# A change to a kernel

A Trainium2 kernel in raw Bass. Each change is traced through the code before it is run; then its result is given, and at the end why.

## The inputs

From the reference program:

~~~python
kernel_name = 'mk_conv_preact_d2_conv_nchw128_r2_3a5c0e'
~~~

The reference program's inputs, by name, type and shape:

~~~text
x: float32 [8, 64, 80, 80]
L0_conv_w_off: float32 [18, 64, 3, 3]
L0_conv_b_off: float32 [18]
L0_conv_w_conv: float32 [64, 64, 3, 3]
L0_conv_b_conv: float32 [64]
L1_conv_gamma: float32 [64]
L1_conv_beta: float32 [64]
L1_conv_w1: float32 [128, 64]
L1_conv_b1: float32 [128]
L1_conv_w2: float32 [64, 128]
L1_conv_b2: float32 [64]
~~~

## The kernel

This version passes the check below. Parts that the changes do not touch are left out, as marked.

~~~python
import itertools
from contextlib import ExitStack
import numpy as np
import concourse.bass as bass
from concourse import mybir
F32 = mybir.dt.float32
BF16 = mybir.dt.bfloat16
F16 = mybir.dt.float16
I32 = mybir.dt.int32
ALU = mybir.AluOpType
ACT = mybir.ActivationFunctionType
AX = mybir.AxisListType
N_IMG, C, H, W = 8, 64, 80, 80
PAIRS = N_IMG // 2
PX = H * W
P = 2 * C
# ... lines 17 to 19 left out
WP = W + 2
HP = H + 2
BAND = 8
BANDS = H // BAND
LAST = PAIRS * BANDS
BPX = BAND * W
TILES = BPX // 128
# ... lines 27 to 32 left out
IMG_ENTRIES = W + PX
X0 = W + 1
# ... lines 35 to 38 left out
AHEAD = 64
# ... lines 40 to 42 left out
PIECE = PX // PIECES
PART = 4
LN_SHIFT = 2.0 ** 30
XBUFS = PAIRS
RING = 3
HALF_NT = NT // 2
ZRING = 3
# ... lines 50 to 57 left out
def constants():
# ... lines 59 to 65 left out
    for j in range(4):
        for dy in range(3):
            for part in (0, C):
                sel[part + PART * (3 * j + dy):part + PART * (3 * j + dy) + 3, dy, j] = 1.0
# ... lines 70 to 89 left out
    put("order", h[:, None] * SPR + np.arange(SPR))
    j = np.arange(GEN)
    put("lower", np.tile((j[None, :] < j[:, None]).reshape(1, -1) * 1.0, (P, 1)))
    return c
class Chain:
    def __init__(self, eng, sem):
        self.eng, self.sem, self.n = eng, sem, 0
    def link(self, ins):
        ins.then_inc(self.sem, 1)
        self.n += 1
        self.eng.wait_ge(self.sem, self.n)
A_LEAD, D_LAG = 12, 14
NORM_IN = A_LEAD + 1
NORM_X1 = BANDS + 2
STAT_SLOTS = (-17, -16, -15, -15)
# ... lines 105 to 112 stand in the diff
    q, rest = divmod(s - offset, BANDS)
    return q if rest == 0 and 0 <= q < PAIRS else None
def program(nc, x_d, w_off_d, b_off_d, w_conv_d, b_conv_d, gamma_d, beta_d, w1_d, b1_d, w2_d, b2_d, const_d, tables, sums, kmap_d, out_d):
    with ExitStack() as ctx:
        def sb(name, shape, dt=F32):
            return ctx.enter_context(nc.sbuf_tensor(name, shape, dt))
        def sem(name):
            return ctx.enter_context(nc.semaphore(name))
        cst = sb("cst", [P, N_CONST])
        def const(name, rows=P):
            a, b = _COLS[name]
            return cst[0:rows, a:b]
        off_lhs = sb("off_lhs", [P, P])
        selz_h = sb("selz_h", [P, 12], F16)
        b_off_raw = sb("b_off_raw", [P, 2 * TAPS])
        conv_lhs = sb("conv_lhs", [P, 2, TAPS, C], F16)
        conv_scale = sb("conv_scale", [P, 4])
        ident_h = sb("ident_h", [P, P], F16)
# ... lines 131 to 138 left out
        xb = [sb(f"xb{k}", [P, X0 + PX + 2 * W]) for k in range(XBUFS)]
# ... lines 140 to 145 left out
        zband = sb("zband", [P, 2, BAND, WP], F16)
        zmoved = sb("zmoved", [P, (ZRING * BAND + 2) * W], F16)
        zeros_h = sb("zeros_h", [P, W], F16)
# ... lines 149 to 152 left out
        wsplit = sb("wsplit", [P, TILES, 2, 2, C], F16)
        wring = sb("wring", [P, 2, RING * BAND + 2, WP], F16)
        xd = sb("xd", [P, 42, 42])
        up = sb("up", [P, BAND, 42])
        hsum = up[:].rearrange("p h w -> p (h w)")[:, 0:BAND * (W // 2)]
        s_band = sb("s_band", [P, BPX], BF16)
        q_band = sb("q_band", [P, BPX], BF16)
        raw = xb[PAIRS - 1]
        at = 0
        w_off_raw = raw[:, at:at + 2 * TAPS * TAPS]
        at += 2 * TAPS * TAPS
        conv_raw = raw[:, at:at + C * TAPS]
        at += C * TAPS
        conv_dup = raw[0:C, at:at + 2 * C * TAPS]
        at += 2 * C * TAPS
# ... lines 168 to 173 stand in the diff
        svs = sb("svs", [P, 2, 28])
        sa = sb("sa", [P, 24])
        b1_gain = sb("b1_gain", [P, 2, 2])
        pos = sb("pos", [P, HALF_NT * 2, 2])
        cell = sb("cell", [P, HALF_NT * 2, 2])
        tent = sb("tent", [P, 2, HALF_NT * 2, 2])
        ent = sb("ent", [P, HALF_NT * 2])
        kmap_px = sb("kmap_px", [H, W, 2])
        kmap = kmap_px[:].rearrange("p w i -> p i w")
        counts_b = sb("counts_b", [P, 2])
        seg = sb("seg", [H, 7, SPR])
        segi = sb("segi", [H, 2, 2, SPR])
        place = sb("place", [H, 2, SPR], F16)
        inside = sb("inside", [P, 4, SLOTS])
        mm = sb("mm", [H, 12])
# ... lines 189 to 195 left out
        hot = prod[0:H].rearrange("p j w -> p (j w)").bitcast(F16)[:, 0:SPR * NSEG].rearrange("p (s n) -> p s n", n=NSEG)
# ... lines 197 to 212 left out
        def windows(dy):
            return bass.AP(patch[:].tensor, patch[:, 0, dy, 0:1].offset,
# ... lines 215 to 217 left out
        def band_of(buf, b):
            return buf[:, X0 + b * BPX:X0 + (b + 1) * BPX]
        def chunk_of(buf, b, k):
            return buf[:, X0 + (2 * b + k) * CPX:X0 + (2 * b + k + 1) * CPX]
        ps = ctx.enter_context(nc.psum_tensor("ps", [P, 8, 512], F32))
        flat = ps[:, :, :].rearrange("p b n -> p (b n)")
        TURN, CONV, TWO, FFN, SMALL = 0, 2, 4, 6, 7
        c_in = sem("c_in"); w_in = sem("w_in")
        setup_dve = sem("setup_dve"); setup_pe = sem("setup_pe"); ready = sem("ready")
        pool_zero = sem("pool_zero"); table_zero = sem("table_zero")
# ... lines 228 to 233 left out
        z_ps = sem("z_ps"); z_high = sem("z_high"); z_sb = sem("z_sb")
        t_ps = sem("t_ps"); tok_ok = sem("tok_ok")
        tok_out = [sem(f"tok_out{k}") for k in range(2)]
        z_shift = [sem(f"z_shift{k}") for k in range(2)]
        off_ps = sem("off_ps"); pos_ok = sem("pos_ok"); idx_ok = sem("idx_ok")
# ... lines 239 to 257 left out
        def _(sp):
            sp.dma_start(cst[:, :], const_d).then_inc(c_in, 16)
            def load_x(q):
                for k in range(PIECES):
                    sp.dma_start(xb[q % XBUFS][:, X0 + k * PIECE:X0 + (k + 1) * PIECE], x_d[q][:, k * PIECE:(k + 1) * PIECE])\
                      .then_inc(x_in[q % XBUFS][k], 16)
            load_x(0)
            for half in range(2):
                sp.dma_start(w_off_raw[half * C:(half + 1) * C, :].rearrange("c (o t) -> c o t", t=TAPS),
                             w_off_d.rearrange("o c a b -> c o (a b)")).then_inc(w_in, 16)
                sp.dma_start(conv_raw[half * C:(half + 1) * C, :],
                             w_conv_d.rearrange("o c a b -> o (c a b)")).then_inc(w_in, 16)
                sp.dma_start(w1_raw[:, half, :], w1_d).then_inc(w_in, 16)
                for k, v in enumerate((b_conv_d, gamma_d, beta_d, None, b2_d)):
                    if v is not None:
                        sp.dma_start(vec[half * C:(half + 1) * C, k:k + 1],
                                     v.rearrange("(c a) -> c a", a=1)).then_inc(w_in, 16)
# ... lines 275 to 281 stand in the diff
                    sp.dma_start(tables[q][a:a + W, 0:C], zero_rows[:, :]).then_inc(table_zero, 16)
                    sp.dma_start(tables[q][a + PX:a + PX + W, C:2 * C], zero_rows[:, :]).then_inc(table_zero, 16)
            def store_tokens(i):
                q, b = divmod(i, BANDS)
                sp.wait_ge(tok_ok, AHEAD + i + 1)
                for im in range(2):
                    for dy in range(2):
                        first = im * IMG_ENTRIES + W - dy * W + b * BPX
                        sp.dma_start(tables[q][first:first + BPX, dy * C:(dy + 1) * C].rearrange("(t p) c -> p t c", p=P),
                                     tok[:, i % 2, :, im, :]).then_inc(tok_out[i % 2], 16)
# ... lines 292 to 297 stand in the diff
                if b % ZRING == ZRING - 1:
                    copies.append((0, BAND - 1, 1))
                sp.wait_ge(z_sb, AHEAD + i + 1)
                sp.wait_ge(off_ps, AHEAD + (i if b == 0 else i - 1))
                for to, first, rows in copies:
                    for dx in range(3):
                        sp.dma_start(zmoved[dx:P - 16:PART, to * W:(to + rows) * W].rearrange("p (h w) -> p h w", w=W),
                                     zband[dx:P - 16:PART, u, first:first + rows, dx:dx + W]).then_inc(z_shift[u], 16)
                if b == 0:
                    sp.dma_start(zmoved[0:P - 16, 0:W], zeros_h[0:P - 16, :]).then_inc(z_shift[u], 16)
                if b == BANDS - 1:
                    sp.dma_start(zmoved[0:P - 16, (at + BAND) * W:(at + BAND + 1) * W], zeros_h[0:P - 16, :]).then_inc(z_shift[u], 16)
            def store_sums(i):
                q, b = divmod(i, BANDS)
                sp.wait_ge(m_sb, AHEAD + 2 * i + 2)
                if b == 0 and q:
                    sp.wait_ge(maps_in, 16 * 4 * q)
                for k in (2, 1, 0):
                    sp.dma_start(sums[k][:, b * BPX:(b + 1) * BPX], m_band[32 * k:32 * k + 2, :]).then_inc(m_out, 16)
            def store_y(i):
                q, b = divmod(i, BANDS)
                u = i % 2
                sp.wait_ge(y_ok, AHEAD + 2 * i + 2)
                sp.dma_start(out_d[q][:, b * BPX:(b + 1) * BPX], e_band[:, u]).then_inc(y_out[u], 16)
            def load_maps(q):
                sp.wait_ge(m_out, AHEAD + 16 * 3 * BANDS * (q + 1))
                for kind in range(3):
                    sp.dma_start(maps[:, kind], sums[kind].rearrange("i (h w) -> h i w", w=W)).then_inc(maps_in, 16)
                sp.dma_start(below[0:H - 1], sums[1][:, W:PX].rearrange("i (h w) -> h i w", w=W)).then_inc(maps_in, 16)
            def store_counts(q):
                sp.wait_ge(kmap_ok, q + 1)
                sp.dma_start(kmap_d.rearrange("(h w) i -> h (w i)", w=W), kmap_px[:].rearrange("p w i -> p (w i)")).then_inc(kmap_out, 16)
            def special(q):
                sp.wait_ge(lst_ok, q + 1)
                runs_here = sp.value_load(runs[0:1, 0:1], min_val=1, max_val=NSEG // SLOTS)
                before = sp.value_load(runs[0:1, 1:2], min_val=0, max_val=NSEG // SLOTS * PAIRS)
                sp.wait_ge(kmap_out, 16 * (q + 1))
                with sp.Fori(0, runs_here) as i:
                    for slot in range(SLOTS):
                        px = sp.value_load(lst[0:1, bass.ds(i * SLOTS + slot, 1)], min_val=0, max_val=PX - SEG)
                        if slot == 0:
                            sp.wait_ge(r_done, AHEAD + before + i)
                        sp.dma_start(counts_b[slot * SEG:(slot + 1) * SEG, :], kmap_d[bass.ds(px, SEG), :]).then_inc(counts_in, 16)
            for s in range(FIRST_SLOT, END_SLOT):
                a, m = inside_all(s + A_LEAD), inside_all(s - D_LAG)
                if s == -10:
                    load_x(1)
                if s == 0:
# ... lines 346 to 364 stand in the diff
        @block.gpsimd
        def _(pool):
            for counter in (d_ok, z_ps, t_ps, wtok_ok, z_sb, z_high, tok_ok, w_sb, w_ps, x1_ok, m_ps, m_sb, feat_ok, h_sb, f_ps, y_ok, e_ok,
                            r_done, conv_ps, off_ps, *tok_out, m_out, *z_shift, *y_out):
                pool.sem_inc(counter, AHEAD)
            nc.gpsimd.memset(zero_rows[:, :], 0.0).then_inc(pool_zero, 1)
# ... lines 371 to 381 stand in the diff
            for n in range(LAST):
                q, b, u = n // BANDS, n % BANDS, n % 2
                if b == 0:
                    for k in range(2):
                        pool.wait_ge(tok_out[k], AHEAD + 16 * 4 * pair_rows(q, k))
                if b % 5 == 0:
                    pool.wait_ge(idx_ok, 2 * q + b // 5 + 1)
                pool.wait_ge(wtok_ok, AHEAD + n - 1)
                for t in range(TILES):
                    for im in range(2):
                        pool.indirect_dma_start(gat[:, u, t, im, :], None, tables[q][:, :],
                                                bass.IndirectOffsetOnAxis(ap=idx_i[:, b * TILES + t, im:im + 1], axis=0))\
                            .then_inc(gat_in[u], 16)
        @block.scalar
        def _(act):
# ... lines 397 to 403 stand in the diff
                nc.scalar.activation(dst, mid, ACT.Exp, scale=-0.5).then_inc(taken, 1)
            def normalised(i):
                q, b = divmod(i, BANDS)
                act.wait_ge(norm_a, q + 1)
                act.wait_ge(z_ps, AHEAD + i)
                act.wait_ge(t_ps, AHEAD + i)
                nc.scalar.activation(g_band[:, :], band_of(xb[q], b), ACT.Identity,
                                     bias=sa[:, 8:9], scale=sa[:, 7:8]).then_inc(g_ok, 1)
            def tokens(i):
                act.wait_ge(t_ps, AHEAD + i + 1)
                act.wait_ge(tok_out[i % 2], AHEAD + 16 * 4 * (i // 2))
                nc.scalar.activation(tok[:, i % 2].rearrange("p t i c -> p (t i c)"), flat[:, TURN * 512:TURN * 512 + BPX],
                                     ACT.Copy).then_inc(tok_ok, 1)
            def partial_sums(i):
                act.wait_ge(z_ps, AHEAD + i + 1)
                act.wait_ge(z_shift[i % 2], AHEAD + 16 * shifts_before(i, i % 2))
                act.wait_ge(z_sb, AHEAD + i)
                nc.scalar.activation(zband[:, i % 2, :, 1:1 + W], ps[:, TWO:TWO + 2, 0:CPX].rearrange("p k (r w) -> p k r w", w=W),
                                     ACT.Copy).then_inc(z_high, 1)
            def high_part(n):
                u = n % 2
                act.wait_ge(corners_ok, n + 1)
                act.wait_ge(w_ps, AHEAD + n)
                nc.scalar.activation(wsplit[:, :, :, 0, :].rearrange("p t i c -> p (t i) c"),
                                     gat[:, u].rearrange("p t i (k c) -> p (t i) k c", k=2)[:, :, 0, 0:C],
# ... lines 429 to 434 stand in the diff
                image = flat[:, TURN * 512:TURN * 512 + BPX].bitcast(F16).rearrange("p (i h w) -> p i h w", i=2, w=W)
                if n % RING == 0 and b > 0:
                    nc.scalar.activation(wring[:, :, 0, 1:1 + W], wring[:, :, RING * BAND, 1:1 + W], ACT.Copy)
                    nc.scalar.activation(wring[:, :, RING * BAND + 1, 1:1 + W], image[:, :, 0, :], ACT.Copy)
                nc.scalar.activation(wring[:, :, at:at + BAND, 1:1 + W], image, ACT.Copy).then_inc(w_sb, 1)
            def features(i):
                q, b = divmod(i, BANDS)
                u, sv = i % 2, svs[:, q % 2]
                src = band_of(xb[q], b)
                act.wait_ge(norm_b, q + 1)
                act.wait_ge(x1_ok, AHEAD + i + 1)
                act.wait_ge(m_ps, AHEAD + 2 * i)
                nc.scalar.activation(s_band[:, :], src, ACT.Sign, bias=sv[:, 8:9], scale=sv[:, 7:8])
                nc.scalar.activation(q_band[:, :], src, ACT.Square, bias=sv[:, 8:9], scale=sv[:, 7:8])
                act.wait_ge(d_ok, AHEAD + i + 1)
# ... lines 450 to 456 left out
                q = i // BANDS
                act.wait_ge(bias_ok, q + 1)
                act.wait_ge(h_ps, 2 * i + k + 1)
                act.wait_ge(f_ps, AHEAD + 2 * i + k - 1)
                for im in range(2):
                    ins = nc.scalar.activation(hid[:, k, im, :], ps[:, TWO + im, 0:CPX], ACT.Relu, bias=b1_gain[:, q % 2, im:im + 1])
                ins.then_inc(h_sb, 1)
            def own_term(i):
                q, b = divmod(i, BANDS)
                u, sv = i % 2, svs[:, q % 2]
                act.wait_ge(norm_b, q + 1)
                act.wait_ge(x1_ok, AHEAD + i + 1)
                act.wait_ge(y_out[u], AHEAD + 16 * (i // 2))
                nc.scalar.activation(e_band[:, u, :], band_of(xb[q], b), ACT.Identity,
                                     bias=sv[:, 24:25], scale=sv[:, 23:24]).then_inc(e_ok, 1)
# ... lines 472 to 478 stand in the diff
                before = act.value_load(runs[0:1, 1:2], min_val=0, max_val=NSEG // SLOTS * PAIRS)
                with act.Fori(0, runs_here) as i:
                    batch = before + i
                    px = []
                    for slot in range(SLOTS):
                        px.append(act.value_load(lst[0:1, bass.ds(i * SLOTS + slot, 1)], min_val=0, max_val=PX - SEG))
                        if slot == 0:
                            act.wait_ge(r_done, AHEAD + before + i)
                        act.wait_ge(lst_ok, q + 1)
                        ins = nc.scalar.activation(patch[:, slot], x[:, bass.ds(px[slot] + X0 - W - 1, 3 * W)].rearrange(
                            "p (r w) -> p r w", w=W)[:, :, 0:SEG + 2], ACT.Identity, bias=sv[:, 8:9], scale=sv[:, 7:8])
                    ins.then_inc(r_act, 1)
                    act.wait_ge(r_dve, batch * 6 + 1)
                    for dy in range(3):
                        ins = nc.scalar.activation(split_pixels(gsq[:, 3 * dy:3 * dy + 3]), windows(dy), ACT.Square)
# ... lines 494 to 541 left out
        def _(v):
# ... lines 543 to 550 left out
            def next_stats(q, first, end):
                for n in range(first, end):
                    v.wait_ge(x_in[q][(n * STAT) // PIECE], 16)
                    ins = nc.vector.bn_stats(stats_a[:, n * 6:(n + 1) * 6], xb[q][:, X0 + n * STAT:X0 + (n + 1) * STAT])
# ... lines 555 to 576 left out
            def setup_offsets():
# ... lines 578 to 580 left out
                for im in range(2):
                    a = slice(im * C, (im + 1) * C)
                    for part in range(2):
                        columns = off_lhs[a, part * C:part * C + 12 * PART].rearrange("p (j a b) -> p j a b", j=4, b=PART)
# ... lines 585 to 595 left out
                link(nc.vector.tensor_copy(selz_h[:, :], const("selz")))
                link(nc.vector.tensor_copy(place[:].rearrange("p a n -> p (a n)"), const("place", H)))
                nc.vector.tensor_tensor(b_both, b_conv, b2, ALU.add).then_inc(ready, 1)
            def late_setup():
                link(nc.vector.tensor_copy(ident_h[:, :], const("ident")))
                link(nc.vector.tensor_reduce(conv_scale[:, 0:1], conv_raw[:, :], AX.X, ALU.max))
                link(nc.vector.tensor_reduce(conv_scale[:, 1:2], conv_raw[:, :], AX.X, ALU.min))
                link(nc.vector.scalar_tensor_tensor(out=conv_scale[:, 0:1], in0=conv_scale[:, 1:2], scalar=-1.0, in1=conv_scale[:, 0:1],
                                                    op0=ALU.mult, op1=ALU.max))
                link(nc.vector.tensor_scalar(conv_scale[:, 2:3], conv_scale[:, 0:1], 1e-30, 1.0 / 256, ALU.max, ALU.mult))
                link(nc.vector.reciprocal(conv_scale[:, 3:4], conv_scale[:, 2:3]))
                dup = conv_dup[:, :].rearrange("p (t a c) -> p t a c", t=TAPS, a=2)
                for a in range(2):
                    ins = nc.vector.tensor_scalar(dup[:, :, a, :], conv_raw[0:C, :].rearrange("p (c t) -> p t c", t=TAPS),
                                                  conv_scale[0:C, 3:4], None, ALU.mult)
                ins.then_inc(ready, 1)
                v.wait_ge(setup_pe, 3)
                turned = flat[:, 0:TAPS * C]
                link(nc.vector.tensor_copy(conv_lhs[:, 0].rearrange("p t c -> p (t c)"), turned))
# ... lines 615 to 620 stand in the diff
                low = zband[C:P, i % 2, :, 1:1 + W].rearrange("p (k r) w -> p k r w", k=2)
                nc.vector.tensor_tensor(low, ps[C:P, TWO:TWO + 2, 0:CPX].rearrange("p k (r w) -> p k r w", w=W), low,
                                        ALU.subtract).then_inc(z_sb, 1)
            def positions(i):
                b = i % BANDS
                t0 = b % (BANDS // 2) * TILES
                v.wait_ge(off_ps, AHEAD + i + 1)
                offs = ps[:, FFN, 0:4 * TILES].rearrange("p (t i o) -> p t i o", i=2, o=2)
                for im in range(2):
                    ins = nc.vector.scalar_tensor_tensor(
                        out=pos[:, 2 * t0:2 * (t0 + TILES), :].rearrange("p (t i) o -> p t i o", i=2)[:, :, im], in0=offs[:, :, im],
                        scalar=1.0 / TAPS, in1=grid_b[:, b * TILES:(b + 1) * TILES, :], op0=ALU.mult, op1=ALU.add)
                ins.then_inc(pos_ok, 1)
                v.wait_ge(pos_ok, i + 1)
            def indices(q, half):
# ... lines 636 to 650 left out
                for dx in range(2):
                    for dy in range(2):
                        ins = nc.vector.tensor_tensor(wgt[:, 2 * t0:2 * (t0 + HALF_NT), 2 * dx + dy], tent[:, dx, :, 0], tent[:, dy, :, 1],
                                                      ALU.mult)
                        if dx + dy < 2:
# ... lines 656 to 658 left out
            def weighted(n, half):
# ... lines 660 to 663 left out
                at = b * 2 * TILES + TILES * half
                wb = wgt[:, at:at + TILES, :].rearrange("p t k -> p (t k)").unsqueeze(2).broadcast_to([P, 4 * TILES, C])
# ... lines 666 to 678 left out
            def residual(n):
# ... lines 680 to 683 left out
                xs = band_of(xb[q % XBUFS], b).rearrange("p (k n) -> p k n", k=2)
                nc.vector.scalar_tensor_tensor(out=xs, in0=ps[:, CONV:CONV + 2, 0:CPX], scalar=conv_scale[:, 2:3], in1=xs,
                                               op0=ALU.mult, op1=ALU.add).then_inc(x1_ok, 1)
            def measure(n):
                q, b = n // BANDS, n % BANDS
                x = xb[q % XBUFS]
# ... lines 690 to 694 left out
            def downsample(i):
                q, b = divmod(i, BANDS)
                img = band_of(xb[q], b).rearrange("p (n b) -> p n b", b=2)
                link(nc.vector.tensor_tensor(hsum, img[:, :, 0], img[:, :, 1], ALU.add))
                hs = hsum.rearrange("p (h a w) -> p h a w", a=2, w=W // 2)
                rows = xd[:, b * (BAND // 2) + 1:(b + 1) * (BAND // 2) + 1, :]
# ... lines 701 to 730 left out
            def norm_bias(q):
                v.wait_ge(gain_ps, q + 1)
                nc.vector.tensor_scalar(b1_gain[:, q % 2, :], ps[:, FFN:FFN + 2, 0], b1, None, ALU.add).then_inc(bias_ok, 1)
            def difference(i):
# ... lines 735 to 737 left out
                half = b * (BAND // 2)
                for a in range(2):
                    link(nc.vector.scalar_tensor_tensor(
                        out=upr[:, :, a, :], in0=xd[:, half + 1:half + 1 + BAND // 2, :], scalar=3.0,
                        in1=xd[:, half + 2 * a:half + 2 * a + BAND // 2, :], op0=ALU.mult, op1=ALU.add))
# ... lines 743 to 747 left out
                nc.vector.scalar_tensor_tensor(out=d_band[:, u, :], in0=d_band[:, u, :], scalar=-1.0 / 64,
                                               in1=band_of(xb[q], b), op0=ALU.mult, op1=ALU.add).then_inc(d_ok, 1)
            def output(i, k):
# ... lines 751 to 754 left out
                nc.vector.tensor_tensor(y, ps[:, FFN, 0:CPX], y, ALU.add).then_inc(y_ok, 1)
# ... lines 756 to 834 left out
            def special(q):
                x, sv = xb[q], svs[:, q % 2]
                runs_here = v.value_load(runs[0:1, 0:1], min_val=1, max_val=NSEG // SLOTS)
                before = v.value_load(runs[0:1, 1:2], min_val=0, max_val=NSEG // SLOTS * PAIRS)
                with v.Fori(0, runs_here) as i:
# ... lines 840 to 846 left out
                    starts = [v.value_load(lst[0:1, bass.ds(i * SLOTS + slot, 1)], min_val=0, max_val=PX - SEG) for slot in range(SLOTS)]
# ... lines 848 to 851 left out
                    nc.vector.tensor_scalar(inside[:, 1], px0, float(PX - W), None, ALU.is_lt)
                    nc.vector.tensor_scalar(inside[:, 2], col0, 0.0, None, ALU.is_gt)
                    rlink(nc.vector.tensor_scalar(inside[:, 3], col0, float(W - SEG), None, ALU.is_lt))
                    for n, dy in enumerate((0, 2)):
                        edge = patch[:, :, dy, :]
                        ins = nc.vector.tensor_tensor(edge, edge, inside[:, n].unsqueeze(2).broadcast_to([P, SLOTS, SEG + 2]), ALU.mult)
                    rlink(ins)
                    for n, dx in ((2, 0), (3, SEG + 1)):
                        edge = patch[:, :, :, dx]
# ... lines 861 to 864 left out
                    for dy in range(3):
                        ins = nc.vector.tensor_tensor(split_pixels(prod[:, 3 * dy:3 * dy + 3, :]), windows(dy),
# ... lines 867 to 871 left out
                    dots = ps[:, FFN, 0:2 * GEN]
                    rlink(nc.vector.tensor_copy(rn[:, 5].rearrange("p j i -> p (j i)"), dots))
                    nc.vector.tensor_scalar(rn[:, 0].rearrange("p j i -> p (j i)"), ps[:, FFN, 2 * GEN:4 * GEN], 1e-24, None,
# ... lines 875 to 908 left out
                    for dy, bank in enumerate((0, 1, TWO)):
                        ins = nc.vector.tensor_tensor(split_pixels(prod[:, 3 * dy:3 * dy + 3, :]),
                                                      split_pixels(ps[:, bank, 0:3 * P].rearrange("p (j w) -> p j w", w=P)), windows(dy),
                                                      ALU.mult)
                        if dy == 2:
# ... lines 914 to 916 left out
                    v.wait_ge(r_dve, batch * 6 + 6)
                    for slot in range(SLOTS):
                        part = slice(slot * SEG, (slot + 1) * SEG)
                        v.wait_ge(lst_ok, q + 1)
                        ins = nc.vector.scalar_tensor_tensor(out=agg1[:, part], in0=x[:, bass.ds(starts[slot] + X0, SEG)], scalar=b_both,
                                                             in1=agg0[:, part], op0=ALU.add, op1=ALU.add)
                    rlink(ins)
                    assert k_own[0] == LINKS, k_own
                    v.wait_ge(r_pe, batch * 4 + 4)
                    nc.vector.tensor_tensor(y_sp[:, :], ps[:, TWO, 0:P], agg1[:, :], ALU.add).then_inc(r_done, 1)
                    v.wait_ge(y_fix, (batch + 1) * (16 * SLOTS))
                nc.vector.memset(done_mark[:, 0:1], 0.0).then_inc(pair_done, 1)
            next_stats(0, 0, 16)
            setup_offsets()
            for s in range(FIRST_SLOT, END_SLOT):
                n, a, m, r = inside_all(s), inside_all(s + A_LEAD), inside_all(s - D_LAG), inside_all(s - 2)
                m1, i1 = inside_all(s + 1 - D_LAG), inside_all(s + A_LEAD - 3)
                norm, norm_in = at_slot(s, NORM_X1), at_slot(s, -NORM_IN)
                if at_slot(s, MAPS + 2) is not None:
                    counts(at_slot(s, MAPS + 2))
                if at_slot(s, MAPS + 4) is not None:
                    ranked(at_slot(s, MAPS + 4))
                if n is not None:
                    link(weighted(n, 0))
                    link(weighted(n, 1))
                if i1 is not None:
                    positions(i1)
                if n is not None:
                    link(add_columns(n))
                    add_rows(n)
                if r is not None:
                    residual(r)
                if norm is not None:
                    variance(svs[:, norm % 2], SMALL, grp_out, ln_in, norm + 1)
                if norm_in is not None:
                    variance(sa, SMALL, grp_out_a, ln_in_a, norm_in + 1)
# ... lines 953 to 964 left out
                        downsample(m1)
                    if m1 % BANDS < BANDS - 1:
                        downsample(m1 + 1)
                    difference(m1)
                if norm is not None:
                    norm_scale(norm)
                if norm_in is not None:
                    input_norm_end(norm_in)
                if a is not None:
                    low_sums(a)
                if m is not None:
                    output(m, 1)
                if r is not None:
                    measure(r)
                    if r % BANDS == BANDS - 1:
# ... lines 980 to 986 stand in the diff
                if at_slot(s, MAPS + 2) is not None:
                    marks(at_slot(s, MAPS + 2))
                for k, offset in enumerate(STAT_SLOTS):
                    if at_slot(s, offset) is not None and at_slot(s, offset) > 0:
                        next_stats(at_slot(s, offset), 4 * k, 4 * k + 4)
                if at_slot(s, -NORM_IN - 1) is not None:
                    input_norm_begin(at_slot(s, -NORM_IN - 1))
                if i1 is not None and i1 % 5 == 4:
                    indices(i1 // BANDS, i1 % BANDS // 5)
                if at_slot(s, MAPS + 4) is not None:
                    listed(at_slot(s, MAPS + 4))
                    special(at_slot(s, MAPS + 4))
        @block.tensor
        def _(pe):
            pe.wait_ge(c_in, 16)
            ident = const("ident")
            pe.wait_ge(ready, 1)
            read = {TURN: None, TWO: None, FFN: None, SMALL: None}
# ... lines 1005 to 1007 left out
            def late_setup():
                pe.wait_ge(ready, 2)
                take(TURN)
                for t in range(TAPS):
                    ins = nc.tensor.transpose(ps[:, t // 8, (t % 8) * C:(t % 8 + 1) * C], conv_dup[:, t * P:(t + 1) * P],
                                              const("ident", C)[:, 0:C])
                ins.then_inc(setup_pe, 1)
                nc.tensor.transpose(ps[:, 3, 0:P], w1_raw[:, :, :].rearrange("p a c -> p (a c)"), ident).then_inc(setup_pe, 1)
                nc.tensor.transpose(ps[:, 2, 0:C], w2_raw[:, :], const("ident", C)[:, 0:C]).then_inc(setup_pe, 1)
                pe.wait_ge(ready, 3)
# ... lines 1018 to 1022 left out
            def gain_bias(q):
                sv = svs[:, q % 2]
                pe.wait_ge(norm_b, q + 1)
                take(FFN)
                take(SMALL)
                for im in range(2):
                    a = slice(im * C, (im + 1) * C)
                    ins = nc.tensor.matmul(ps[:, FFN + im, 0:1], w1_dup[a, :], sv[a, 16:17], start=True, stop=True)
                ins.then_inc(gain_ps, 1)
                read[FFN] = read[SMALL] = (bias_ok, q + 1)
            def partial_sums(i):
                pe.wait_ge(g_ok, i + 1)
                take(TWO)
                for k in range(2):
                    ins = nc.tensor.matmul(ps[:, TWO + k, 0:CPX], off_lhs[:, :], g_band[:, k * CPX:(k + 1) * CPX],
                                           start=True, stop=True)
                ins.then_inc(z_ps, 1)
                read[TWO] = (z_sb, AHEAD + i + 1)
            def tokens(i):
                pe.wait_ge(g_ok, i + 1)
                take(TURN)
                for t in range(TILES):
                    ins = nc.tensor.transpose(ps[:, TURN + t // 4, (t % 4) * P:(t % 4 + 1) * P], g_band[:, t * P:(t + 1) * P], ident)
                ins.then_inc(t_ps, 1)
                read[TURN] = (tok_ok, AHEAD + i + 1)
            def offsets(i):
                b = i % BANDS
# ... lines 1050 to 1059 stand in the diff
            def turn_back(n):
                pe.wait_ge(wtok_ok, AHEAD + n + 1)
                take(TURN)
                for im in range(2):
                    for t in range(TILES):
                        k = im * TILES + t
                        ins = nc.tensor.transpose(flat[:, TURN * 512 + k * C:TURN * 512 + (k + 1) * C].bitcast(F16),
                                                  wsplit[:, t, im].rearrange("p a c -> p (a c)"), ident_h[:, :])
                ins.then_inc(w_ps, 1)
                read[TURN] = (w_sb, AHEAD + n + 1)
            def convolve(n, k):
                b = n % BANDS
                first = 1 + BAND * (n % RING) + k * ROWS
                if k == 1 and b < BANDS - 1:
                    pe.wait_ge(w_sb, AHEAD + n + 2)
# ... lines 1075 to 1079 left out
                for a in range(2):
                    for t in order:
                        dy, dx = t // 3, t % 3
                        lo = 1 if b == 0 and k == 0 and dy == 0 else 0
                        hi = ROWS - 1 if b == BANDS - 1 and k == 1 and dy == 2 else ROWS
                        for im in range(2):
                            ins = nc.tensor.matmul(ps[im * C:(im + 1) * C, CONV + k, lo * W:hi * W], conv_lhs[:, a, t, :],
                                                   wring[:, im, first - 1 + dy + lo:first - 1 + dy + hi, dx:dx + W],
                                                   start=(a == 0 and t == order[0]), stop=(a == 1 and t == order[-1]))
                ins.then_inc(conv_ps, 1)
            def hidden(i, k):
# ... lines 1091 to 1094 left out
                for im in range(2):
                    a = slice(im * C, (im + 1) * C)
                    ins = nc.tensor.matmul(ps[:, TWO + im, 0:CPX], w1_gain[a, q % 2, :], chunk_of(xb[q], b, k)[a, :], start=True, stop=True)
                ins.then_inc(h_ps, 1)
                read[TWO] = (h_sb, AHEAD + 2 * i + k + 1)
            def second(i, k):
                pe.wait_ge(h_sb, AHEAD + 2 * i + k + 1)
                take(FFN)
                for im in range(2):
                    ins = nc.tensor.matmul(ps[im * C:(im + 1) * C, FFN, 0:CPX], w2_lhs[:, :], hid[:, k, im, :], start=True, stop=True)
                ins.then_inc(f_ps, 1)
                read[FFN] = (y_ok, AHEAD + 2 * i + k + 1)
# ... lines 1107 to 1141 left out
            def special(q):
                take(TURN)
                take(FFN)
                pe.wait_ge(lst_ok, q + 1)
                runs_here = pe.value_load(runs[0:1, 0:1], min_val=1, max_val=NSEG // SLOTS)
                before = pe.value_load(runs[0:1, 1:2], min_val=0, max_val=NSEG // SLOTS * PAIRS)
                with pe.Fori(0, runs_here) as i:
# ... lines 1149 to 1152 left out
                    for j in range(GEN):
                        nc.tensor.matmul(ps[:, FFN, 2 * j:2 * j + 2], prod[:, j, :], const("blk")[:, 0:2], start=True, stop=True)
                    for j in range(GEN):
                        ins = nc.tensor.matmul(ps[:, FFN, 2 * GEN + 2 * j:2 * GEN + 2 * j + 2], gsq[:, j, :],
# ... lines 1157 to 1162 left out
                                               wrep[:, j].rearrange("p i c -> p (i c)"), ident, start=True, stop=True)
                    ins.then_inc(r_pe, 1)
                    pe.wait_ge(r_dve, batch * 6 + 6)
                    pe.wait_ge(lst_ok, q + 1)
                    for im in range(2):
                        a = slice(im * C, (im + 1) * C)
                        ins = nc.tensor.matmul(ps[:, im, 0:P], w1_dup[a, :], agg0[a, :], start=True, stop=True)
                    ins.then_inc(r_pe, 1)
                    pe.wait_ge(r_act, batch * 5 + 5)
                    pe.wait_ge(lst_ok, q + 1)
                    for im in range(2):
                        ins = nc.tensor.matmul(ps[im * C:(im + 1) * C, TWO, 0:P], w2_lhs[:, :], hid_sp[:, im, :], start=True, stop=True)
                    ins.then_inc(r_pe, 1)
                    pe.wait_ge(r_done, AHEAD + batch + 1)
            for s in range(FIRST_SLOT, END_SLOT):
                n, c1, c0 = inside_all(s), inside_all(s - 2), inside_all(s - 1)
                a, m, i = inside_all(s + A_LEAD), inside_all(s - D_LAG), inside_all(s + A_LEAD - 2)
                norm, norm_in = at_slot(s, NORM_X1), at_slot(s, -NORM_IN)
                if m is not None:
                    hidden(m, 0)
                if m is not None:
                    pixel_sums(m, 0)
                if c1 is not None:
                    convolve(c1, 1)
                if norm is not None:
                    group_mean(svs[:, norm % 2], grp_in, grp_out, norm + 1, ln_in, 2 * norm + 1)
                if norm_in is not None:
                    group_mean(sa, grp_in_a, grp_out_a, norm_in + 1, ln_in_a, norm_in + 1)
                if at_slot(s, NORM_X1 + 1) is not None:
                    gain_bias(at_slot(s, NORM_X1 + 1))
                if at_slot(s, MAPS + 1) is not None:
                    small_step(at_slot(s, MAPS + 1), 1)
                if at_slot(s, MAPS + 3) is not None:
                    small_step(at_slot(s, MAPS + 3), 3)
                if m is not None:
                    hidden(m, 1)
                    second(m, 0)
                if a is not None:
                    tokens(a)
                if m is not None:
                    pixel_sums(m, 1)
                if a is not None:
                    partial_sums(a)
                if n is not None:
                    turn_back(n)
                if m is not None:
                    second(m, 1)
                if c0 is not None:
                    convolve(c0, 0)
                if i is not None and at_slot(s, MAPS + 4) is None:
                    offsets(i)
                if at_slot(s, MAPS + 1) is not None:
# ... lines 1215 to 1221 stand in the diff
                    special(at_slot(s, MAPS + 4))
                    if i is not None:
                        offsets(i)
_INS = ["x", "L0_conv_w_off", "L0_conv_b_off", "L0_conv_w_conv", "L0_conv_b_conv", "L1_conv_gamma", "L1_conv_beta",
        "L1_conv_w1", "L1_conv_b1", "L1_conv_w2", "L1_conv_b2"]
def kernel(**inputs):
    import concourse.bacc as bacc
    from concourse.bass_utils import run_bass_kernel_spmd as run
    nc = bacc.Bacc("TRN2", target_bir_lowering=False, num_devices=1)
    arrays, args = {}, []
    for name in _INS:
        a = np.ascontiguousarray(inputs[name])
        if name == "x":
            a = a.reshape(PAIRS, P, PX)
        arrays[name] = a
        args.append(nc.dram_tensor(name, a.shape, F32, kind="ExternalInput").ap())
    arrays["consts"] = constants()
    args.append(nc.dram_tensor("consts", (P, N_CONST), F32, kind="ExternalInput").ap())
    args.append([nc.dram_tensor(f"table{q}", (2 * IMG_ENTRIES, ENTRY), F32).ap() for q in range(PAIRS)])
    args.append(nc.dram_tensor("sums", (3, 2, PX), F32).ap())
    args.append(nc.dram_tensor("kmap_d", (PX, 2), F32).ap())
    out = nc.dram_tensor("y", (PAIRS, P, PX), F32, kind="ExternalOutput").ap()
# ... lines 1244 to 1246 left out
~~~

## The check

Each version is built for the chip and then run in the instruction-level simulator with its race detector on. The run must end, and the outputs must be finite and agree with the reference within bounds. A version can fail by a data race, a semaphore race, a deadlock, NaN or inf, wrong values, a read of memory that it has not written, or a refusal by the build. The simulator fills memory that was never written with NaN and refuses most reads of bytes that still belong to an earlier tile.

## Change 1, to the kernel above

~~~diff
--- before.py
+++ after.py
@@ -105,8 +105,9 @@
 MAPS = D_LAG + BANDS
 FIRST_SLOT, END_SLOT = -NORM_IN - 1, BANDS * (PAIRS - 1) + MAPS + 5
 SHIFTS = [3 + 3 * (b % ZRING == 0 and b > 0) + 3 * (b % ZRING == ZRING - 1) + (b == 0) + (b == BANDS - 1) for b in range(BANDS)]
+ZFULL = 3000
 def shifts_before(i, u):
-    return sum(SHIFTS[k % BANDS] for k in range(i) if k % 2 == u)
+    return sum(SHIFTS[k % BANDS] if k >= BANDS else 3 for k in range(i) if k % 2 == u)
 def inside_all(i):
     return i if 0 <= i < LAST else None
 def at_slot(s, offset):
@@ -168,6 +169,7 @@
         w1_raw = raw[:, at:at + 2 * C].rearrange("p (a c) -> p a c", a=2)
         at += 2 * C
         w2_raw = raw[0:C, at:at + HID]
+        zfull = raw[:, ZFULL:ZFULL + HP * W // 2].bitcast(F16)
         stats = sb("stats", [P, CHUNKS * 6])
         stats_a = sb("stats_a", [P, 16 * 6])
         b_mean = sb("b_mean", [P, 2])
@@ -275,7 +277,7 @@
             sp.dma_start(vec[:, 3:4], b1_d.rearrange("(c a) -> c a", a=1)).then_inc(w_in, 16)
             sp.dma_start(w2_raw[:, :], w2_d).then_inc(w_in, 16)
             sp.dma_start(b_off_raw[:, :], b_off_d.rearrange("(a n) -> a n", a=1).broadcast_to([P, 2 * TAPS])).then_inc(w_in, 16)
-            sp.wait_ge(pool_zero, 4)
+            sp.wait_ge(pool_zero, 5)
             for q in range(PAIRS):
                 for im in range(2):
                     a = im * IMG_ENTRIES
@@ -292,6 +294,12 @@
             def shift_taps(i):
                 b, u = i % BANDS, i % 2
                 at = 1 + BAND * (b % ZRING)
+                if i < BANDS:
+                    sp.wait_ge(z_sb, AHEAD + i + 1)
+                    for dx in range(3):
+                        sp.dma_start(zfull[dx:P - 16:PART, (1 + b * BAND) * W:(1 + (b + 1) * BAND) * W].rearrange("p (h w) -> p h w", w=W),
+                                     zband[dx:P - 16:PART, u, :, dx:dx + W]).then_inc(z_shift[u], 16)
+                    return
                 copies = [(at, 0, BAND)]
                 if b % ZRING == 0 and b > 0:
                     copies.append((1 + BAND * ZRING, 0, 1))
@@ -346,19 +354,20 @@
                     load_x(2)
                 if s == BANDS // 2:
                     sp.wait_ge(ready, 3)
+                    sp.wait_ge(off_ps, AHEAD + BANDS)
                     load_x(3)
                 if at_slot(s, MAPS) is not None:
                     load_maps(at_slot(s, MAPS))
                 if at_slot(s, MAPS + 3) is not None:
                     store_counts(at_slot(s, MAPS + 3))
-                if a is not None and a % BANDS == 1:
+                if a is not None and a % BANDS == 1 and a > BANDS:
                     shift_taps(a - 1)
                 if a is not None:
                     store_tokens(a)
                 if m is not None:
                     store_sums(m)
                     store_y(m)
-                if a is not None and a % BANDS > 0:
+                if a is not None and (a % BANDS > 0 or a == 0):
                     shift_taps(a)
                 if at_slot(s, MAPS + 4) is not None:
                     special(at_slot(s, MAPS + 4))
@@ -371,11 +380,10 @@
             nc.gpsimd.memset(zeros_h[:, :], 0.0).then_inc(pool_zero, 1)
             nc.gpsimd.memset(zband[:], 0.0).then_inc(pool_zero, 1)
             nc.gpsimd.memset(zmoved[:, :], 0.0).then_inc(pool_zero, 1)
+            nc.gpsimd.memset(zfull, 0.0).then_inc(pool_zero, 1)
             nc.gpsimd.memset(wring[:], 0.0).then_inc(pool_zero, 1)
             nc.gpsimd.memset(patch[:], 0.0).then_inc(pool_zero, 1)
-            for k in range(PAIRS):
-                if k == PAIRS - 1:
-                    pool.wait_ge(ready, 3)
+            for k in range(PAIRS - 1):
                 nc.gpsimd.memset(xb[k][:, 0:X0], 0.0).then_inc(pool_zero, 1)
                 nc.gpsimd.memset(xb[k][:, X0 + PX:], 0.0).then_inc(pool_zero, 1)
             pool.wait_ge(table_zero, 16 * 4 * PAIRS)
@@ -397,7 +405,7 @@
             own = Chain(act, act_own)
             act.preload_act_table_set("natural_log_exp_and_others")
             act.wait_ge(c_in, 16)
-            act.wait_ge(pool_zero, 5)
+            act.wait_ge(pool_zero, 3)
             def rsqrt_seed(src, mid, dst, given, taken, count):
                 act.wait_ge(given, count)
                 own.link(nc.scalar.activation(mid, src, ACT.Ln))
@@ -429,6 +437,8 @@
                                      ACT.Copy).then_inc(high_ok, 1)
             def to_ring(n):
                 b, at = n % BANDS, 1 + BAND * (n % RING)
+                if n == 0:
+                    act.wait_ge(pool_zero, 6)
                 act.wait_ge(w_ps, AHEAD + n + 1)
                 act.wait_ge(conv_ps, AHEAD + 2 * (n - 2))
                 act.wait_ge(w_sb, AHEAD + n)
@@ -472,7 +482,8 @@
             def special(q):
                 x, sv = xb[q], svs[:, q % 2]
                 act.wait_ge(lst_ok, q + 1)
-                act.wait_ge(pool_zero, 6 + 2 * PAIRS)
+                act.wait_ge(pool_zero, 7 + 2 * (PAIRS - 1))
+                act.wait_ge(ready, 3)
                 for u in range(2):
                     act.wait_ge(y_out[u], AHEAD + 16 * pair_rows(q, u))
                 runs_here = act.value_load(runs[0:1, 0:1], min_val=1, max_val=NSEG // SLOTS)
@@ -615,6 +626,8 @@
                 link(nc.vector.tensor_tensor(conv_lhs[:, 1].rearrange("p t c -> p (t c)"), turned,
                                              conv_lhs[:, 0].rearrange("p t c -> p (t c)"), ALU.subtract))
                 link(nc.vector.tensor_copy(w1_dup[:, :], ps[:, 3, 0:P]))
+                nc.vector.memset(xb[PAIRS - 1][:, 0:X0], 0.0)
+                nc.vector.memset(xb[PAIRS - 1][:, X0 + PX:], 0.0)
                 nc.vector.tensor_copy(w2_lhs[:, :], ps[:, 2, 0:C]).then_inc(ready, 1)
             def low_sums(i):
                 v.wait_ge(z_high, AHEAD + i + 1)
@@ -980,7 +993,7 @@
                         norm_begin(r // BANDS)
                 if norm is not None:
                     norm_gain(norm)
-                if s == -8:
+                if s == 0:
                     late_setup()
                 if at_slot(s, MAPS) is not None:
                     extremes(at_slot(s, MAPS))
@@ -1050,10 +1063,11 @@
                 for u in range(2):
                     pe.wait_ge(z_shift[u], AHEAD + 16 * shifts_before(i + 1 if b == BANDS - 1 else i + 2, u))
                 take(FFN)
+                moved, top = (zfull, b * BAND) if i < BANDS else (zmoved, b % ZRING * BAND)
                 for n in range(TILES):
                     for dy in range(3):
-                        at = (b % ZRING * BAND + dy) * W + n * P
-                        ins = nc.tensor.matmul(ps[:, FFN, 4 * n:4 * n + 4], zmoved[:, at:at + P], selz_h[:, 4 * dy:4 * dy + 4],
+                        at = (top + dy) * W + n * P
+                        ins = nc.tensor.matmul(ps[:, FFN, 4 * n:4 * n + 4], moved[:, at:at + P], selz_h[:, 4 * dy:4 * dy + 4],
                                                start=(dy == 0), stop=(dy == 2))
                 ins.then_inc(off_ps, 1)
                 read[FFN] = (pos_ok, i + 1)
@@ -1215,7 +1229,7 @@
                     small_step(at_slot(s, MAPS + 1), 2)
                 if at_slot(s, MAPS + 3) is not None:
                     small_step(at_slot(s, MAPS + 3), 4)
-                if s == -8:
+                if s == 0:
                     late_setup()
                 if at_slot(s, MAPS + 4) is not None:
                     small_step(at_slot(s, MAPS + 4), 5)
~~~

### Trace

**1. The hunks, in order.**
- `ZFULL = 3000`; `shifts_before` counts 3 per band for k < 10.
- `zfull` is an F16 view of `raw`, which is `xb[3]`, columns 3000 on.
- SP's table zeroing waits `pool_zero` 5 instead of 4.
- `shift_taps(i)` for i < 10 copies into `zfull` and returns.
- SP's loop: `load_x(3)` also waits `off_ps` AHEAD+10, and the shift conditions change.
- Pool: a memset of `zfull` is added; the edge memsets cover only `xb[0..2]`, and the `ready` wait is gone.
- ACT: start wait 5→3; `to_ring(0)` waits 6; `special` waits 13 and `ready` 3.
- DVE: the edges of `xb[3]` are cleared in `late_setup`, which moves from s=-8 to s=0.
- PE: `offsets` picks `zfull` or `zmoved`; `late_setup` moves from s=-8 to s=0.

**2. Bounds and aliasing of `zfull`.** HP·W/2 = 82·80/2 = 3280 words, so it covers columns 3000..6280 of 81+6400+160 = 6641. As F16 that is 6560 elements, 82 rows of 80. The raw weights take 162+576+1152+128 = 2018 columns, then HID more; HID's value is left out, and 982 columns remain before 3000. The last read, at b=9, n=4, dy=2, starts at (72+2)·80+512 = 6432 and ends at 6560, which is exact. The view fits.

**3. Are rows and shift counts right for pair 0?** Band b writes rows 1+8b to 8+8b: band 0 gives 1..8, band 4 gives 33..40, band 9 gives 73..80. Rows 0 and 81 stay zero from Pool. Each band issues 3 DMAs on `z_shift[u]`, matching 3 in `shifts_before`. `offsets(4)` needs rows up to 41, that is band 5, and waits for `shifts_before(6, u)`, which includes it. `offsets(9)` waits `shifts_before(10, u)`. The counts agree.

**4. Does SP issue each shift once?** a=0 meets `a == 0` and issues 0. a=1 skips the first call because `a > BANDS` fails, then issues 1. a=10 issues none; a=11 (s=-1) issues 10 and then 11. For i=10 the old path waits `off_ps` AHEAD+10, supplied by PE's `offsets(9)` at s=-1. No cycle appears there. `zband` reuse is held by `act.wait_ge(z_shift[i % 2], AHEAD + 16 * shifts_before(i, i % 2))`.

**5. Pool's counter.** The visible memsets are `zero_rows` 1, `zeros_h` 2, `zband` 3, `zmoved` 4, `zfull` 5, `wring` 6, `patch` 7, then six edges to 13. SP's 5 covers `zfull` and `zmoved`; ACT's 3 covers `zband`; 6 covers `wring`; 7+2·3 = 13 covers `patch` and the edges. All match, provided no increment hides between the two hunks, and the old constants (6 + 2·PAIRS) agree with that.

**6. Can `load_x(3)` overwrite live data?** At s=5 SP waits `ready` 3, after DVE has consumed the raw weights, and `off_ps` AHEAD+10, after the last read of `zfull`. The new DVE memsets write columns 0..81 and 6481..6641. The first overlaps only `w_off_raw` (0..162), consumed by the earlier `setup_offsets`; its weights-reading lines are partly left out. The load itself starts at X0. This place closes.

**7. PSUM in the moved PE `late_setup`.** It writes banks 0 and 1 after `take(TURN)`, plus banks 3 and 2, which are the CONV banks. At s=0, c0 = inside_all(-1) and c1 = inside_all(-2) are None, so no convolution has used banks 2 and 3. The first, `convolve(0, 0)`, is at s=1, behind PE's `ready` 3 wait. The bank use holds.

**8. Can the two halves of `late_setup` block each other?** DVE waits `setup_pe` 3. PE first does `offsets(10)`, whose FFN take needs `pos_ok` 10 from `positions(9)`; DVE has i1 = 0+12-3 = 9 at s=0, earlier in that slot. `take(TURN)` then needs `w_sb` AHEAD+1 from `to_ring(0)`. ACT's loop order is left out, but nothing printed makes `to_ring(0)` need DVE's late setup. No cycle is shown.

**9. Who uses what `late_setup` makes, before the end of s=0?** Its first line is `link(nc.vector.tensor_copy(ident_h[:, :], const("ident")))`, the only printed writer of `ident_h`. Its printed reader is `turn_back(n)`: `wsplit[:, t, im].rearrange("p a c -> p (a c)"), ident_h[:, :]`. At s=0, n=0, so PE calls `turn_back(0)` in that very slot. In PE's program it precedes `offsets(10)` and the block `if s == 0: late_setup()`, whose `pe.wait_ge(ready, 2)` is the first printed wait able to cover the copy.

**10. Could `turn_back(0)` be ordered by its own waits?** It has `pe.wait_ge(wtok_ok, AHEAD + n + 1)`, value AHEAD+1, and `take(TURN)`, for which `read[TURN]` is `(tok_ok, AHEAD + 13)` from `tokens(12)`. The latter comes from ACT and says nothing of `ident_h`. The increment of `wtok_ok` stands in left-out lines, but it comes after the column and row sums of band 0. On DVE in slot 0 the order is `weighted(0, 0)`, `weighted(0, 1)`, `positions(9)`, `add_columns(0)`, `add_rows(0)`, `low_part(0)`, then `low_sums(12)`, and only after that `late_setup`. The `wsplit` halves are finished before the identity copy is issued. No printed wait links that copy to the PE read.

Before the change, s=-8 put DVE's copy eight slots earlier, and PE's own `late_setup` there waited `ready` 2 and 3 before any `turn_back`.

**11. Could DVE still be first in time?** After `add_rows(0)`, DVE must run `low_sums(12)`, a subtraction over PSUM, before the copy. PE reached its `wtok_ok` wait after `partial_sums(12)`, issued ahead of `turn_back(0)`; `tokens(12)` and `partial_sums(12)` need nothing from DVE's gathered sums and can finish during them. So PE starts its ten transposes while the copy is still behind other DVE work.

Could the copy precede the read by force? That would need PE to depend on it, and the reverse dependency is what the program has: DVE's later `v.wait_ge(setup_pe, 3)` waits for PE transposes issued after `turn_back(0)`. `ident_h` is its own buffer, so its bytes are still unwritten NaN at the read. The same pair is also unordered, a race on any schedule.

**12. Weighing.** The `zfull` path, counters, PSUM banks and reload close. The fault is the late identity: `turn_back(0)` reads `ident_h` before `late_setup` at the end of slot 0 has written it. The missing order also makes a data race, but the read comes first in time and finds never-written memory, ahead of the conflicting write and of any NaN in an output. The forecast is a failure by reading unwritten memory, with a race report as the nearest alternative.

Verdict before the run: it reads memory that it has not written, or goes out of bounds (chance of passing: 4 in 100).

### Result

The version read memory that it had not written, or went out of bounds.

~~~text
RuntimeError: Attempt to read data for sbuf tensor ident_h (id: 12) accessed memory that's uninitialized
~~~

## Trying a fix

Steps 9 to 11 found it: the message's `ident_h` is the one `turn_back(0)` reads in slot 0, before DVE's moved `late_setup` copies it. A repair needs that copy ahead of `ready` 1, which PE awaits before its loop; moving only it keeps both `late_setup` calls at s=0.

~~~diff
--- before.py
+++ after.py
@@ -606,8 +606,8 @@
                 link(nc.vector.tensor_copy(blk_bf[:, :], const("blk")))
                 link(nc.vector.tensor_copy(selz_h[:, :], const("selz")))
+                link(nc.vector.tensor_copy(ident_h[:, :], const("ident")))
                 link(nc.vector.tensor_copy(place[:].rearrange("p a n -> p (a n)"), const("place", H)))
                 nc.vector.tensor_tensor(b_both, b_conv, b2, ALU.add).then_inc(ready, 1)
             def late_setup():
-                link(nc.vector.tensor_copy(ident_h[:, :], const("ident")))
                 link(nc.vector.tensor_reduce(conv_scale[:, 0:1], conv_raw[:, :], AX.X, ALU.max))
                 link(nc.vector.tensor_reduce(conv_scale[:, 1:2], conv_raw[:, :], AX.X, ALU.min))
~~~

The linked copy completes before the `tensor_tensor` that raises `ready` to 1, and PE waits for that value before any transpose, so both the unwritten read and the race close. The number of links stays the same and no buffer is added. `conv_lhs` and `conv_scale` are first used at s=1 and s=2, after the moved setup. The remaining risk is a second fault hidden by the first, in the left-out loop order of ACT or around `zfull`. Chance of passing: 85 in 100.

The patched version passed the check.

The pass confirms that a copy ordered before `ready` 1 covers the read; it gives no result from a chip, where the patched version was not run. The patch cures the fault with no added wait or link. It gives up deferring one copy, which now precedes `ready` 1 and PE's start; the rest of both `late_setup` calls stays at s=0. Placing it ahead of `ready` 1 is one choice and not a need: the repair requires only that the copy is complete before an increment that PE awaits ahead of `turn_back(0)`.

## Why change 1 failed

Engines synchronise only through semaphores (the Trainium skill, The Big Picture), so a cross-engine read needs a wait that covers the write. Until the change, PE's `ready` waits at s=-8 gave that order; now its wait before the loop does. A chip could be harmed by the unpatched order: with nothing to order the pair, the transposes can use whatever the buffer held (not run).

The trace in hindsight. The forecast was right, and steps 9 to 11 decided it. The recounted numbers hold: `zfull` ends at 6280 of 6641 and its last read at element 6560; `pool_zero` reaches 13; `offsets(10)` needs `pos_ok` 10; `turn_back(0)` makes ten transposes.

Steps 2, 6, 8, 10 and 11 leaned on left-out lines: the value of HID, part of `setup_offsets`, ACT's loop order, the increment of `wtok_ok`, and the time at which PE reaches its reads. The first result settles that a read met unwritten memory. The patched version's pass bears out step 8: both halves of `late_setup` stand at the end of slot 0, and no deadlock appears. It also shows that the `zfull` path and its counts, which the patch leaves alone, pass this check.

To carry over. When a setup routine is moved later into a software-pipelined loop, check on every engine that each reader of what it writes is ordered after the writes it needs, by a wait that covers them. The readers include those in slots that now come before the routine and those in calls earlier in its own slot.
